# A change to a kernel

A Trainium2 kernel in Tile. Each change is traced through the code before it is run; then its result is given, and at the end why.

## The inputs

From the reference program:

~~~python
kernel_name = 'mk_recurrent_d1_jaxref_r4_cfdb0b'
_drawn_inputs = setup_inputs
def setup_inputs(seed: int=0):
    np.random.seed(seed)
    _w = jnp.asarray
    def _L0_attn_setup():
        import jax, jax.numpy as jnp
        import numpy as np
        B, T, D, H = (4, 512, 256, 16)
        HD = D // H
        def l2_norm(x, eps=1e-12):
            return x / jnp.maximum(jnp.linalg.norm(x, axis=-1, keepdims=True), eps)
        key = jax.random.key(seed)
        ks = jax.random.split(key, 11)
        std = 0.02
        w = lambda k, shape: jax.random.normal(k, shape, jnp.float32) * std
        return dict(x=jax.random.normal(ks[0], (B, T, D), jnp.float32), Wq=w(ks[1], (D, D)), Wk=w(ks[2], (D, D)), Wv=w(ks[3], (D, D)), Wgamma=w(ks[4], (D, H)), Wf1=w(ks[5], (D, HD)), Wf2=w(ks[6], (HD, D)), Wog1=w(ks[7], (D, HD)), Wog2=w(ks[8], (HD, D)), norm_w=jnp.ones((D,), jnp.float32), Wo=w(ks[9], (D, D)))
    _L0_attn_in = _L0_attn_setup()
    def _L0_ffn_setup():
        import jax, jax.numpy as jnp
        import numpy as np
        B, S, D = (2, 512, 256)
        E, K, DFF = (8, 2, 4 * 256)
        EPS_GATE = 1e-08
        EPS_LN = 1e-05
        key = jax.random.key(seed)
        ks = jax.random.split(key, 4)
        scaled = lambda k, shape, fan: jax.random.normal(k, shape, jnp.float32) / np.sqrt(fan).astype(np.float32)
        return {'x': jax.random.normal(ks[0], (B, S, D), jnp.float32), 'Wg': scaled(ks[1], (D, E), D), 'bg': jnp.zeros((E,), jnp.float32), 'W1': scaled(ks[2], (E, D, DFF), D), 'b1': jnp.zeros((E, DFF), jnp.float32), 'W2': scaled(ks[3], (E, DFF, D), DFF), 'b2': jnp.zeros((E, D), jnp.float32), 'gamma': jnp.ones((D,), jnp.float32), 'beta': jnp.zeros((D,), jnp.float32)}
    _L0_ffn_in = _L0_ffn_setup()
    _d = {'L0_attn_x': _L0_attn_in['x'], 'L0_attn_Wq': _L0_attn_in['Wq'], 'L0_attn_Wk': _L0_attn_in['Wk'], 'L0_attn_Wv': _L0_attn_in['Wv'], 'L0_attn_Wgamma': _L0_attn_in['Wgamma'], 'L0_attn_Wf1': _L0_attn_in['Wf1'], 'L0_attn_Wf2': _L0_attn_in['Wf2'], 'L0_attn_Wog1': _L0_attn_in['Wog1'], 'L0_attn_Wog2': _L0_attn_in['Wog2'], 'L0_attn_norm_w': _L0_attn_in['norm_w'], 'L0_attn_Wo': _L0_attn_in['Wo'], 'L0_ffn_Wg': _L0_ffn_in['Wg'], 'L0_ffn_bg': _L0_ffn_in['bg'], 'L0_ffn_W1': _L0_ffn_in['W1'], 'L0_ffn_b1': _L0_ffn_in['b1'], 'L0_ffn_W2': _L0_ffn_in['W2'], 'L0_ffn_b2': _L0_ffn_in['b2'], 'L0_ffn_gamma': _L0_ffn_in['gamma'], 'L0_ffn_beta': _L0_ffn_in['beta']}
    _x0 = _d['L0_attn_x']
    _d['L0_attn_x'] = jax.random.normal(jax.random.fold_in(jax.random.key(seed), 1), (8, 512, 256), dtype=_x0.dtype)
    del _x0
    return _d
def setup_inputs(seed=0):
    import zlib
    import numpy as np
    out = dict(_drawn_inputs(seed))
    spreads = {'L0_attn_norm_w': (1.0, 0.2),
     'L0_ffn_bg': (0.0, 0.1),
     'L0_ffn_b1': (0.0, 0.365),
     'L0_ffn_b2': (0.0, 0.1),
     'L0_ffn_gamma': (1.0, 0.2),
     'L0_ffn_beta': (0.0, 0.404)}
    factors = {'L0_attn_Wgamma': 8.0,
     'L0_attn_Wf1': 8.0,
     'L0_attn_Wf2': 8.0,
     'L0_attn_Wog1': 8.0,
     'L0_attn_Wog2': 8.0}
    for name, (base, spread) in spreads.items():
        noise = np.random.default_rng([zlib.crc32(name.encode()), seed]).standard_normal(out[name].shape)
        drawn = base * np.exp(spread * noise) if base else spread * noise
        out[name] = jnp.asarray(drawn.astype(out[name].dtype))
    for name, factor in factors.items():
        out[name] = (out[name] * factor).astype(out[name].dtype)
    return out
~~~

## The kernel

This version passes the check below. Parts that the changes do not touch are left out, as marked.

~~~python
from contextlib import ExitStack
from itertools import zip_longest
import concourse.bass as bass
import concourse.tile as tile
from concourse import mybir
from concourse.masks import make_identity
from concourse._compat import with_exitstack
F32 = mybir.dt.float32
I32 = mybir.dt.int32
AF = mybir.ActivationFunctionType
ALU = mybir.AluOpType
AX = mybir.AxisListType
PSUM = bass.MemoryType.PSUM
DRAM = bass.MemoryType.DRAM
# ... lines 15 to 20 stand in the diff
PART = 0.85
TS = 256
@with_exitstack
def recurrent_attn_moe_kernel(
    ctx: ExitStack,
    tc: tile.TileContext,
    x: bass.AP,
    Wq: bass.AP,
    Wk: bass.AP,
    Wv: bass.AP,
    Wgamma: bass.AP,
    Wf1: bass.AP,
    Wf2: bass.AP,
    Wog1: bass.AP,
    Wog2: bass.AP,
    norm_w: bass.AP,
    Wo: bass.AP,
    Wg: bass.AP,
    bg: bass.AP,
# ... lines 40 to 46 left out
):
    nc = tc.nc
    B, T, D = x.shape
    H = Wgamma.shape[1]
    HD = D // H
    E, _, DFF = W1.shape
    KD = D // P
    NF = DFF // P
    NTB = T // NB
    NP = B * NB // P
    NT = NTB * NP
    HP = P // HD
    SB = HB * HD
    NSB = P // SB
    NX = 2 * NT * P // TS + E - 1
    assert B * H == P and KD == 2 and 2 * NB == P and B * NB == 512 and NP == 4
    assert len(CS) == NTB and NSB <= 4 and 2 * SB <= P
    const = ctx.enter_context(tc.tile_pool(name="const", bufs=1))
    dram = ctx.enter_context(tc.tile_pool(name="dram", bufs=1, space=DRAM))
    ps_c = ctx.enter_context(tc.tile_pool(name="ps_c", bufs=1, space=PSUM))
    ps_p = ctx.enter_context(tc.tile_pool(name="ps_p", bufs=4, space=PSUM))
    def bank(name):
        return ps_p.tile([P, 512], F32, tag="ps", name=name)
    ident = const.tile([P, P], F32, name="ident")
    make_identity(nc, ident)
    eps = const.tile([P, 1], F32, name="eps")
    nc.gpsimd.memset(eps, 1e-5)
    ones = const.tile([P, P], F32, name="ones")
    nc.gpsimd.memset(ones, 1.0)
    upper = const.tile([P, P], F32, name="upper")
    nc.gpsimd.affine_select(
        upper, ones, pattern=[[1, P]], base=0, channel_multiplier=-1,
        compare_op=ALU.is_gt, fill=0.0,
    )
    heads = const.tile([P, HB], F32, name="heads")
    nc.vector.tensor_reduce(
        heads,
        ident.rearrange("p (s h k) -> p h s k", h=HB, k=HD),
# ... lines 85 to 98 stand in the diff
            (kt_d, [NB, P, HD], "kt"),
            (ro_d, [B // 2, 2 * C, NB // C, 2 * D], "ro"),
            (o_d, [NB, B, D], "o"),
            (att_d, [B // 2, P, D], "att"),
        ):
            to.append(dram.tile(shape, F32, name=f"{name}_{s}"))
    share = const.tile([P, 2, NT], F32, name="share")
# ... lines 106 to 113 stand in the diff
    gam_sb = const.tile([P, D], F32, name="gam_sb")
# ... lines 115 to 127 stand in the diff
    def load_weight(name, w, n):
        t = setup.tile([P, KD, n], F32, name=name, bufs=1)
# ... lines 130 to 136 stand in the diff
    def norm(s):
        xt = xn[:, s * NP : (s + 1) * NP]
        mv = setup.tile([P, NP, 2], F32, name="mv")
        for n in range(NP):
            st = setup.tile([P, 6], F32, name="st", bufs=4)
            nc.vector.bn_stats(st, xt[:, n])
            nc.vector.bn_aggr(mv[:, n], st)
        rstd = setup.tile([P, NP], F32, name="rstd")
        nc.scalar.activation(rstd, mv[:, :, 1], AF.Sqrt, bias=eps)
        nc.vector.reciprocal(rstd, rstd)
        for n in range(NP):
            nc.vector.tensor_scalar(
# ... lines 149 to 163 stand in the diff
    wq_sb = load_weight("wq_sb", Wq, D)
    wv_sb = load_weight("wv_sb", Wv, D)
# ... lines 166 to 173 stand in the diff
        for j in range(KD):
            pt = bank("pt")
            for n in range(NP):
                nc.tensor.transpose(
                    pt[:, n * P : (n + 1) * P], xn[:, s * NP + n, j * P : (j + 1) * P], ident
# ... lines 179 to 202 stand in the diff
            rows = dst.rearrange("(b h) k t -> h k b t", h=H)[piece * HP : (piece + 1) * HP]
# ... lines 204 to 234 stand in the diff
                for j in range(KD):
                    nc.tensor.matmul(
                        pv[:, k * D : (k + 1) * D],
                        xT[:, j, (n + k) * P : (n + k + 1) * P],
                        wv_sb[:, j],
                        start=(j == 0),
                        stop=(j == KD - 1),
                    )
            st = stage()
            nc.scalar.copy(st, pv)
            for bb in range(2):
                nc.scalar.dma_start(
                    v_d[s][n : n + 2, :, bb].rearrange("c t d -> t c d"),
                    st[bb * NB : (bb + 1) * NB].rearrange("p (c d) -> p c d", c=2),
                )
# ... lines 250 to 256 stand in the diff
    nc.tensor.transpose(pb[:, : E * NF], b1r, ident[: E * NF, : E * NF])
    nc.vector.tensor_copy(b1T, pb[:, : E * NF])
    def route(gp, wide, hot1, hot2, both):
        shape = [P, NT, E]
        sums = [both]
        step = 1
        while step < NT:
            t = gp.tile(shape, F32, tag="sums", name="sums", bufs=2)
            nc.vector.tensor_copy(t[:, :step], sums[-1][:, :step])
            nc.vector.tensor_tensor(
                t[:, step:], sums[-1][:, step:], sums[-1][:, : NT - step], ALU.add
            )
            sums.append(t)
            step *= 2
        upto = sums[-1]
        before = gp.tile(shape, F32, name="before")
# ... lines 273 to 280 left out
        whole = gp.tile([P, E], I32, name="whole")
# ... lines 282 to 296 left out
        base = gp.tile([P, E], F32, name="base")
# ... lines 298 to 306 left out
        for i, hot in enumerate((hot1, hot2)):
            at = gp.tile(shape, F32, tag="sums", name="at", bufs=2)
# ... lines 309 to 326 left out
        nc.gpsimd.iota(nth, [[P, NFREE]], base=0, channel_multiplier=1)
# ... lines 328 to 341 left out
        nc.vector.tensor_reduce(skipped, skip, AX.X, ALU.add)
        nc.vector.tensor_tensor(nthf, nthf, skipped, ALU.add)
        nc.vector.tensor_copy(free, nthf)
        first = gp.tile([P, NX], I32, name="first")
        nc.gpsimd.iota(first, [[TS, NX]], base=0, channel_multiplier=0)
        firstf = gp.tile([P, NX], F32, name="firstf")
        nc.vector.tensor_copy(firstf, first)
        tiles = [P, NX, E]
        past = gp.tile(tiles, F32, name="past")
        nc.vector.tensor_tensor(
            past,
            firstf.unsqueeze(2).to_broadcast(tiles),
            end.unsqueeze(1).to_broadcast(tiles),
            ALU.is_ge,
        )
        which = gp.tile([P, NX], F32, name="which")
# ... lines 358 to 368 stand in the diff
        nc.vector.tensor_copy(numberf, number)
        nc.vector.tensor_tensor(
            past,
            which.unsqueeze(2).to_broadcast(tiles),
            numberf.unsqueeze(1).to_broadcast(tiles),
            ALU.is_equal,
        )
        pick = [P, NX, NF, E]
        picked = gp.tile(pick, F32, name="picked")
        nc.vector.tensor_tensor(
            picked,
            past.unsqueeze(2).to_broadcast(pick),
            b1T.rearrange("p (e f) -> p f e", e=E).unsqueeze(1).to_broadcast(pick),
# ... lines 382 to 387 stand in the diff
            def wide(t):
                return t.unsqueeze(2).to_broadcast(shape)
            rank = gp.tile([P, E], F32, name="rank")
            for e in range(E):
                nc.gpsimd.memset(rank[:, e : e + 1], float(E - e))
            lg = gp.tile(shape, F32, name="lg")
            nc.vector.tensor_tensor(
                lg,
                pg[:, : NT * E].rearrange("p (n e) -> p n e", e=E),
                bg_sb.unsqueeze(1).to_broadcast(shape),
                ALU.add,
            )
            m = gp.tile([P, NT], F32, name="m")
            nc.vector.tensor_reduce(m, lg, AX.X, ALU.max)
            nc.vector.tensor_tensor(lg, lg, wide(m), ALU.subtract)
            w = gp.tile(shape, F32, name="w")
            nc.scalar.activation(w, lg, AF.Exp)
            tot = gp.tile([P, NT], F32, name="tot")
            nc.vector.tensor_reduce(tot, w, AX.X, ALU.add)
            nc.vector.reciprocal(tot, tot)
            nc.vector.tensor_tensor(w, w, wide(tot), ALU.mult)
            def first_of_largest(v, name):
                top = gp.tile([P, NT], F32, name=f"top{name}")
                nc.vector.tensor_reduce(top, v, AX.X, ALU.max)
                hot = gp.tile(shape, F32, name=f"hot{name}")
                nc.vector.tensor_tensor(hot, v, wide(top), ALU.is_equal)
                nc.vector.tensor_tensor(
                    hot, hot, rank.unsqueeze(1).to_broadcast(shape), ALU.mult
                )
                first = gp.tile([P, NT], F32, name=f"first{name}")
                nc.vector.tensor_reduce(first, hot, AX.X, ALU.max)
                nc.vector.tensor_tensor(hot, hot, wide(first), ALU.is_equal)
                return top, hot
            top1, hot1 = first_of_largest(w, "1")
            rest = gp.tile(shape, F32, name="rest")
            nc.vector.scalar_tensor_tensor(rest, hot1, -2.0, w, ALU.mult, ALU.add)
# ... lines 424 to 440 stand in the diff
                in_=what,
                in_offset=None,
            )
            tc.declare_no_dep(ins.ins, group="scatter", reason="no two have the same row")
            tc.add_to_no_dep_group("scatter", ins.ins)
    def op(size):
        return 0.08 + size / 960
    def fetch(s):
        raw = sp.tile([P, 3, HD, NB], F32, tag="raw", name="raw", bufs=1)
        nc.sync.dma_start(
            raw.rearrange("p n k t -> p n (k t)"), kqd_d[s].rearrange("n p k t -> p n (k t)")
        )
        g = sp.tile([P, NB], F32, name="g")
        nc.sync.dma_start(g, g_d[s])
        made[s] = raw, g
    def turn_keys(s):
        raw, g = made[s]
        X = sp.tile([P, 3, NB, HD], F32, name="X", bufs=1)
        for m in (0, 2, 1):
# ... lines 460 to 465 stand in the diff
        size = 1
        for m in shape:
            size *= m
        axes = "abcd"[: len(shape)]
        return t[:, :size].rearrange(
            f"p ({' '.join(axes)}) -> p {' '.join(axes)}", **dict(zip(axes, shape))
        )
    def paired(one, other):
        for a, b in zip_longest(one, other, fillvalue=None):
# ... lines 475 to 485 left out
    def fine(s):
        C = CS[s]
# ... lines 488 to 522 left out
        sums = []
        def reduce_one():
            if sums:
                to, pr = sums.pop(0)
# ... lines 527 to 557 left out
    def hand_over(s, l):
        C = CS[s]
        if l == C - 2:
            _, _, _, _, fq, pcs = made[s]
# ... lines 562 to 574 left out
    def solve(s, lo, hi, tag):
        C = CS[s]
# ... lines 577 to 588 left out
        def add(l):
# ... lines 590 to 592 left out
            if l == 1 and hi == NB // C:
                nc.sync.dma_start(
                    kt_d[s].rearrange("t p k -> p t k"),
                    made[s][2].rearrange("p c j w -> p (c j) w")[:, :, C:],
                )
                solved.append(s)
        for l in range(C - 1, 0, -1):
# ... lines 600 to 602 left out
            yield Do(cost, add, l)
    def fine_cost(s):
        C = CS[s]
        n = NB // C
        return (
            8 * op(NB * HD)
            + C * op(n * HD)
            + sum(5 * op(n * (i + 1) * HD) for i in range(C))
# ... lines 611 to 626 stand in the diff
        S = cp[0].tile([P, 4, 4, SB], F32, name="S")
        nc.vector.memset(S, 0.0)
        now["S"] = S
    def load_values(s, c):
        C = CS[s]
        VZ = vz[groups.index((s, c)) % 2]
        for q in range(4):
            nc.sync.dma_start(
                VZ[32 * q : 32 * q + C],
                v_d[s][q, c * C : (c + GC) * C].rearrange("(c i) b d -> i c (b d)", i=C),
            )
        now["values", s, c] = VZ
    def load_keys(s, c):
        C = CS[s]
        KT = cp[0].tile([P, 2 * D], F32, name="KT")
# ... lines 642 to 650 left out
    def by_state(s, c):
        C = CS[s]
        FA, PcF = made[s][:2]
        S = now["S"]
        for m in range(4):
            for q in range(4):
                for b in range(NSB):
                    lo = b * SB
# ... lines 659 to 676 left out
        for store in pending:
# ... lines 678 to 681 left out
    def add_v(s, c):
        C = CS[s]
# ... lines 684 to 695 left out
        def store():
            if 2 * C == 32:
                nc.gpsimd.dma_start(
                    ro_d[s].rearrange("q r c d -> (q r) c d")[:, c - 1 : c + 1], RO
                )
                return
            for q in range(4):
                nc.gpsimd.dma_start(
                    ro_d[s][q, :, c - 1 : c + 1], RO[32 * q : 32 * q + 2 * C]
                )
        if c % 2 == 1:
            pending.append(store)
        if c % GC == GC - 1:
            at = groups.index((s, c - GC + 1)) + 2
            if at < len(groups):
                load_values(*groups[at])
    def by_keys(s, c):
        C = CS[s]
        KT, ro = now["keys", s, c], now["ro"]
        for m in range(4):
            for q in range(4):
                for b in range(NSB):
                    lo = m * P + b * SB
# ... lines 719 to 725 left out
    def renew():
        S = cp[0].tile([P, 4, 4, SB], F32, name="S")
        for h in range(HB):
            at = slice(h * HD, (h + 1) * HD)
# ... lines 730 to 746 left out
        C = CS[s]
        if lo == 0:
            now["R", s] = cp[0].tile([P, C, NB // C, HD], F32, name="R", bufs=1)
        R = now["R", s]
# ... lines 751 to 760 left out
    def output(s, lo, hi, tag):
        C = CS[s]
        n = hi - lo
        Z = made[s][2][:, lo:hi]
        R = now["R", s][:, :, lo:hi]
# ... lines 766 to 778 left out
        def add(j):
            o = O[:, :, j:]
            nc.vector.tensor_tensor(o, o, kept.pop(j), ALU.add)
        def store():
            at = slice(lo * C, hi * C)
            nc.sync.dma_start(
                o_d[s][at].rearrange("t b (h v) -> (b h) t v", v=HD),
                O.rearrange("p c i v -> p (c i) v"),
            )
            if hi == NB // C:
                written.append(s)
        for j in range(C):
            cost = op(n * (C - j) * HD)
            yield Do(cost, product, j)
            if j:
                yield Do(cost, add, j)
        yield Do(0.0, store)
# ... lines 796 to 802 stand in the diff
            w1 = mp.tile([P, KD, DFF], F32, name="w1")
            nc.sync.dma_start(w1, W1[bass.ds(e, 1)].rearrange("o (j p) f -> p (o j) f", p=P))
            w2 = mp.tile([P, NF, D], F32, name="w2")
# ... lines 806 to 812 stand in the diff
            return xs
        def turn(xs):
            pt = bank("pt").rearrange("p (j t) -> p j t", j=KD)
            for j in range(KD):
                for n in range(TS // P):
                    nc.tensor.transpose(
                        pt[:, j, n * P : (n + 1) * P], xs[:, n, j * P : (j + 1) * P], ident
                    )
# ... lines 821 to 835 stand in the diff
                h = mp.tile([P, 2, TS], F32, name="h", bufs=6)
                hs.append(h)
                for k in range(2):
                    for j in range(KD):
                        nc.tensor.matmul(
                            ph[:, k],
                            w1[:, j, (f + k) * P : (f + k + 1) * P],
                            xT[:, j],
                            start=(j == 0),
                            stop=(j == KD - 1),
                        )
                for k in range(2):
                    nc.scalar.activation(
# ... lines 849 to 882 stand in the diff
    experts_cost = NX * (4 * 1.9 + 0.9 + 2 * 3.9)
    def moments(pool, t, i, mv):
        st = pool.tile([P, 6], F32, name="st_f", bufs=4)
        nc.vector.bn_stats(st, t)
        nc.vector.bn_aggr(mv[:, i], st)
    def deviation(pool, mv):
        r = pool.tile([P, 2, NP], F32, name="r", bufs=4)
# ... lines 890 to 892 left out
        nc.vector.scalar_tensor_tensor(r[:, 1], mv[:, :, 0], -1.0, r[:, 0], ALU.mult, ALU.mult)
        return r
    def normed(t, i, r):
        nc.scalar.activation(
            t, t, AF.Identity, bias=r[:, 1, i : i + 1], scale=r[:, 0, i : i + 1]
        )
    def attend(s):
        pool = cp[0]
        o = pool.tile([P, NP, D], F32, name="o_f", bufs=1)
        t = pool.tile([P, NP, D], F32, tag="t_f", name="by_state", bufs=1)
        for bb in range(2):
            at = slice(bb * NB, (bb + 1) * NB)
# ... lines 905 to 935 left out
        zT = pool.tile([P, NP, KD, P], F32, tag="t_f", name="zT", bufs=1)
        for i in range(0, NP, 2):
            pz = bank("pz").rearrange("p (n j t) -> p n j t", n=2, j=KD)
            for k in range(2):
                for j in range(KD):
                    nc.tensor.transpose(pz[:, k, j], o[:, i + k, j * P : (j + 1) * P], ident)
            nc.scalar.copy(zT[:, i : i + 2], pz)
            yield 1.0
        for i in range(0, NP, 2):
            po = bank("po").rearrange("p (n d) -> p n d", n=2)
            for k in range(2):
                for j in range(KD):
                    nc.tensor.matmul(
                        po[:, k], zT[:, i + k, j], wo_sb[:, j],
                        start=(j == 0), stop=(j == KD - 1),
                    )
            nc.scalar.copy(o[:, i : i + 2], po)
# ... lines 953 to 990 stand in the diff
        r = yield from deviation(fp, mv)
        for i in range(NP):
            normed(g[:, i], i, r)
        yield 1.0
        wide = [P, NP, D]
        nc.vector.tensor_tensor(g, g, gam_sb.unsqueeze(1).to_broadcast(wide), ALU.mult)
        yield 1.2
        nc.vector.tensor_tensor(g, g, bet_sb.unsqueeze(1).to_broadcast(wide), ALU.add)
        nc.scalar.activation(g, g, AF.Silu)
# ... lines 1000 to 1022 stand in the diff
    nw_sb = setup.tile([P, KD], F32, name="nw_sb", bufs=1)
    for j in range(KD):
        nc.sync.dma_start(nw_sb[:, j : j + 1], norm_w[j * P : (j + 1) * P].unsqueeze(1))
    for j in range(KD):
        nc.vector.tensor_scalar_mul(wo_sb[:, j], wo_sb[:, j], nw_sb[:, j : j + 1])
    WAIT = "nothing to do yet"
    class Work:
        def __init__(self, lanes):
            self.lanes = lanes
            self.queue = []
            self.credit = 0.0
            self.turn = 0
        def spend(self, share):
            self.credit += share
            waiting = 0
            while self.queue and self.credit > 0 and waiting < self.lanes:
                self.turn = (self.turn + 1) % min(self.lanes, len(self.queue))
                cost = next(self.queue[self.turn], None)
                if cost is None:
                    self.queue.pop(self.turn)
                elif cost is WAIT:
# ... lines 1044 to 1047 left out
            if not self.queue or waiting:
                self.credit = 0.0
    def both(share, other):
        for _ in range(8):
            inner.spend(share / 8)
            between.spend(share / 16)
            beside.spend(other / 8)
    late = ExitStack()
    def everything_else():
        for s in range(1, NTB):
            xT = transposed(s)
            yield 1.0
# ... lines 1060 to 1072 stand in the diff
        n = NB // CS[s]
        if s < 2:
            return paired(
                solve(s, 0, n // 2, "scratch_a"), solve(s, n // 2, n, "scratch_o")
            )
        return paired(
            solve(s, 0, n, "scratch_a"), output(s - 2, 0, NB // CS[s - 2], "scratch_o")
        )
    def attention():
        for s in range(NTB):
            while s not in written:
                yield WAIT
            yield from attend(s)
    def recurrence():
        for s in range(NTB):
            yield from fine(s)
            while s > 1 and (s - 2, 0) not in loaded:
                yield WAIT
            yield from with_output(s)
        s, n = NTB - 2, NB // CS[NTB - 2]
        while (s, 0) not in loaded:
# ... lines 1094 to 1098 left out
        while (s, 0) not in loaded:
# ... lines 1100 to 1106 left out
    def stretch(s):
        C = CS[s]
        n = NB // C
        while s not in solved:
# ... lines 1111 to 1115 left out
        for c in range(n):
# ... lines 1117 to 1131 left out
            if c == 1 and s and s < NTB - 1:
                load_output(s - 1, 0, NB // CS[s - 1])
            if s == NTB - 1 and c == n // 2:
                while s - 1 not in written:
                    inner.spend(1.0)
                load_output(s, 0, n // 2)
            both(0.1 * cost, 0.25 * per_chunk)
    fetch(0)
    turn_keys(0)
    inner.queue.append(recurrence())
    between.queue.append(attention())
    open_chain(ctx.enter_context(tc.tile_pool(name="chain", bufs=2)))
    cost = fine_cost(0)
    for _ in range(4):
        both(cost / 4, EARLY / 4)
    while 0 not in solved:
        inner.spend(1.0)
    begin_chain()
# ... lines 1150 to 1156 stand in the diff
    store_chunks()
    load_output(NTB - 1, n // 2, n)
    while inner.queue or beside.queue or between.queue:
        inner.spend(3.0)
        between.spend(3.0)
        beside.spend(3.0)
    late.close()
# ... lines 1164 to 1169 left out
def kernel(**inputs):
# ... lines 1171 to 1177 left out
    for name in _INS:
        a = _np.ascontiguousarray(inputs[name])
        arrays[f"in_{name}_dram"] = a
        args.append(nc.dram_tensor(f"in_{name}_dram", a.shape, _mybir.dt.from_np(a.dtype), kind="ExternalInput").ap())
    for i, (shape, dtype) in enumerate(_OUTS):
        dt = _mybir.dt.from_np(_np.dtype(dtype))
        args.append(nc.dram_tensor(f"out_{i}_dram", shape, dt, kind="ExternalOutput").ap())
# ... lines 1185 to 1189 left out
~~~

## The check

Each version is built for the chip and then run in the instruction-level simulator with its race detector on. The run must end, and the outputs must be finite and agree with the reference within bounds. A version can fail by a data race, a semaphore race, a deadlock, NaN or inf, wrong values, a read of memory that it has not written, or a refusal by the build. The simulator fills memory that was never written with NaN and refuses most reads of bytes that still belong to an earlier tile. Tile gives a tile its slot at its first write; tiles of one tag take their slots in the order in which the code first writes them, while other ready work may be reordered; a deadlock over slots is found when the kernel is built. The race detector takes semaphore waits and drains, with what follows from them, as order. Queue order serves between TensorE's matmuls and transposes, except in the row-tile case below; on another engine it does not order a compute instruction's write after an earlier compute instruction's read, whatever the distance. It also counts as data races, when nothing orders them, two engines on one PSUM bank and 32-partition quadrant, reads included; two matmuls from different row tiles of one tiling mode into one bank and quadrant; and two Pool instructions in which different Q7 cores both read or both write the same 16 partitions, the cores being counted from each operand's start partition. A wait on an engine's compute instruction covers its earlier compute instructions. Most reads of SBUF or PSUM bytes last written under another tensor's name are refused, padding included.

## Change 1, to the kernel above

~~~diff
--- before.py
+++ after.py
@@ -15,6 +15,7 @@
 P = 128
 NB = 64
 CS = [16, 16, 16, 16, 16, 16, 16, 16]
+GC = 2
 HB = 4
 EARLY = 50.0
 LEAD = 10.0
@@ -85,14 +86,16 @@
         AX.XY,
         ALU.add,
     )
-    xs_dram = dram.tile([NX * TS, D], F32, name="xs_dram")
-    y_dram = dram.tile([NX * TS, D], F32, name="y_dram")
-    kqd_d, g_d, og_d, v_d, fq_d, pc_d, kt_d, ro_d, o_d, att_d = ([] for _ in range(10))
+    DX = D + 2
+    xs_dram = dram.tile([NX * TS, DX], F32, name="xs_dram")
+    y_dram = dram.tile([NT * P + P, D], F32, name="y_dram")
+    kqd_d, g_d, og_d, f1_d, v_d, fq_d, pc_d, kt_d, ro_d, o_d, att_d = ([] for _ in range(11))
     for s, C in enumerate(CS):
         for to, shape, name in (
             (kqd_d, [3, P, HD, NB], "kqd"),
             (g_d, [P, NB], "g"),
             (og_d, [HD, B * NB], "og"),
+            (f1_d, [HD, B * NB], "f1"),
             (v_d, [B // 2, NB, 2, D], "v"),
             (fq_d, [P, HD, 2 * NB], "fq"),
             (pc_d, [P, HD, NB // C], "pc"),
@@ -106,8 +109,6 @@
     slot = const.tile([P, 2, NT], I32, name="slot")
     free = const.tile([P, NX * TS // P - 2 * NT], I32, name="free")
     owner = const.tile([P, NX], I32, name="owner")
-    owned = const.tile([P, NX], F32, name="owned")
-    b2_sb = const.tile([E, D], F32, name="b2_sb")
     bias = const.tile([P, NX, NF], F32, name="bias")
     wo_sb = const.tile([P, KD, D], F32, name="wo_sb")
     wog2_sb = const.tile([HD, D], F32, name="wog2_sb")
@@ -115,13 +116,20 @@
     bet_sb = const.tile([P, D], F32, name="bet_sb")
     bg_sb = const.tile([P, E], F32, name="bg_sb")
     sp = ctx.enter_context(tc.tile_pool(name="inner", bufs=2))
+    vz = []
+    for i in range(2):
+        t = sp.tile([P, GC, 2 * D], F32, name=f"vz{i}", bufs=1)
+        nc.gpsimd.memset(t, 0.0)
+        vz.append(t)
     PC = ps_c.tile([P, 4, 4, P], F32, name="PC")
     nc.vector.memset(PC, 0.0)
     def rows_of(ap, s, bb):
         return ap.rearrange("(c bb) t d -> bb t c d", bb=2)[bb, s * NB : (s + 1) * NB]
     prologue = ctx.enter_context(ExitStack())
     tokens = prologue.enter_context(tc.tile_pool(name="tokens", bufs=1, side="right"))
-    xn = tokens.tile([P, NT, D], F32, name="xn")
+    rows = tokens.tile([P, NT, DX], F32, name="rows")
+    xn = rows[:, :, :D]
+    nc.gpsimd.iota(rows[:, :, D].bitcast(I32), [[P, NT]], base=0, channel_multiplier=1)
     b1T = tokens.tile([P, E * NF], F32, name="b1T")
     projecting = ExitStack()
     setup = projecting.enter_context(tc.tile_pool(name="setup", bufs=2, side="right"))
@@ -130,7 +138,7 @@
         nc.sync.dma_start(t, w.rearrange("(j p) n -> p j n", p=P))
         return t
     def load_tokens(s):
-        for bb, queue in enumerate((nc.sync, nc.scalar)):
+        for bb, queue in enumerate((nc.gpsimd if s % 2 else nc.sync, nc.scalar)):
             queue.dma_start(
                 xn[bb * NB : (bb + 1) * NB, s * NP : (s + 1) * NP], rows_of(x, s, bb)
             )
@@ -149,15 +157,16 @@
                 xt[:, n], xt[:, n], mv[:, n, 0:1], rstd[:, n : n + 1],
                 ALU.subtract, ALU.mult,
             )
-    wfg_sb = setup.tile([P, KD, 64 + HD], F32, name="wfg_sb", bufs=1)
+    FG = 96 + E
+    wfg_sb = setup.tile([P, KD, FG], F32, name="wfg_sb", bufs=1)
     nc.gpsimd.memset(wfg_sb, 0.0)
-    wg_sb = load_weight("wg_sb", Wg, E)
-    for s in range(NTB):
+    load_tokens(0)
+    for lo, n, w in ((0, HD, Wf1), (32, H, Wgamma), (64, HD, Wog1), (96, E, Wg)):
+        nc.sync.dma_start(
+            wfg_sb[:, :, lo : lo + n], w.rearrange("(j p) n -> p j n", p=P)
+        )
+    for s in range(1, NTB):
         load_tokens(s)
-    for lo, w in ((0, Wf1), (32, Wgamma), (64, Wog1)):
-        nc.sync.dma_start(
-            wfg_sb[:, :, lo : lo + HD], w.rearrange("(j p) n -> p j n", p=P)
-        )
     wf2_sb = setup.tile([HD, D], F32, name="wf2_sb", bufs=1)
     nc.sync.dma_start(wf2_sb, Wf2)
     wk_sb = load_weight("wk_sb", Wk, D)
@@ -166,8 +175,19 @@
     nc.sync.dma_start(bg_sb, bg.partition_broadcast(P))
     b1r = setup.tile([E * NF, P], F32, name="b1r", bufs=1)
     nc.sync.dma_start(b1r, b1.rearrange("e (f p) -> (e f) p", p=P))
-    zero = const.tile([P, D], F32, name="zero")
+    gating = ExitStack()
+    gp = gating.enter_context(tc.tile_pool(name="gate", bufs=1))
+    b2_sb = gp.tile([P, 4, D], F32, name="b2_sb")
+    nc.gpsimd.memset(b2_sb, 0.0)
+    for q in range(4):
+        for n in range(4):
+            lo = 32 * q + E * n
+            nc.gpsimd.dma_start(b2_sb[lo : lo + E, n], b2)
+    zero = const.tile([P, DX], F32, name="zero")
     nc.gpsimd.memset(zero, 0.0)
+    nc.gpsimd.iota(
+        zero[:, D : D + 1].bitcast(I32), [[1, 1]], base=NT * P, channel_multiplier=1
+    )
     pg = bank("pg")
     def transposed(s):
         xT = setup.tile([P, KD, B * NB], F32, name="xT")
@@ -179,24 +199,30 @@
                 )
             nc.scalar.copy(xT[:, j], pt)
         return xT
-    def logits(s, xT):
+    def project_by(w, xT, lo, hi):
+        pp = bank("pp")
+        for j in range(KD):
+            nc.tensor.matmul(
+                pp[: hi - lo], w[:, j, lo:hi], xT[:, j], start=(j == 0), stop=(j == KD - 1)
+            )
+        return pp
+    def narrow(s, xT):
+        pfg = project_by(wfg_sb, xT, 0, FG)
+        gs = setup.tile([FG, B * NB], F32, name="gs", bufs=2)
+        nc.scalar.copy(gs, pfg[:FG])
         for n in range(NP):
-            for j in range(KD):
-                nc.tensor.matmul(
-                    pg[:, (s * NP + n) * E : (s * NP + n + 1) * E],
-                    xT[:, j, n * P : (n + 1) * P],
-                    wg_sb[:, j],
-                    start=(j == 0),
-                    stop=(j == KD - 1),
-                )
+            nc.tensor.transpose(
+                pg[:, (s * NP + n) * E : (s * NP + n + 1) * E],
+                gs[96:FG, n * P : (n + 1) * P],
+                ident[96:FG, 96:FG],
+            )
+        for lo, to in ((0, f1_d), (64, og_d)):
+            nc.scalar.dma_start(to[s], gs[lo : lo + HD])
+        nc.scalar.dma_start(
+            g_d[s].rearrange("(b h) t -> h b t", h=H),
+            gs[32 : 32 + H].rearrange("p (b t) -> p b t", b=B),
+        )
     def project(s, xT):
-        def project_by(w, lo, hi):
-            pp = bank("pp")
-            for j in range(KD):
-                nc.tensor.matmul(
-                    pp[: hi - lo], w[:, j, lo:hi], xT[:, j], start=(j == 0), stop=(j == KD - 1)
-                )
-            return pp
         def stage():
             return setup.tile([P, B * NB], F32, tag="stage", name="st_p", bufs=3)
         def spread(dst, piece, src):
@@ -204,31 +230,22 @@
             nc.sync.dma_start(
                 rows.rearrange("h k b t -> (h k) b t"), src.rearrange("p (b t) -> p b t", b=B)
             )
-        pfg = project_by(wfg_sb, 0, 64 + HD)
-        gs = setup.tile([64 + HD, B * NB], F32, name="gs", bufs=1)
-        f1 = gs[:HD]
-        nc.scalar.copy(f1, pfg[:HD])
-        nc.scalar.activation(gs[32 : 32 + H], pfg[32 : 32 + H], AF.Sigmoid)
-        nc.scalar.copy(gs[64:], pfg[64 : 64 + HD])
-        nc.sync.dma_start(
-            g_d[s].rearrange("(b h) t -> h b t", h=H),
-            gs[32 : 32 + H].rearrange("p (b t) -> p b t", b=B),
-        )
-        nc.sync.dma_start(og_d[s], gs[64:])
+        f1 = setup.tile([HD, B * NB], F32, name="f1", bufs=1)
+        nc.sync.dma_start(f1, f1_d[s])
+        for n, w in ((0, wk_sb), (1, wq_sb)):
+            for i in range(KD):
+                pp = project_by(w, xT, i * P, (i + 1) * P)
+                st = stage()
+                nc.scalar.activation(st, pp, AF.Silu)
+                spread(kqd_d[s][n], i, st)
+                yield 1.8
         for i in range(KD):
             pd = bank("pd")
             nc.tensor.matmul(pd, wf2_sb[:, i * P : (i + 1) * P], f1, start=True, stop=True)
             st = stage()
             nc.scalar.activation(st, pd, AF.Sigmoid)
             spread(kqd_d[s][2], i, st)
-        yield 3.5
-        for n, w in ((0, wk_sb), (1, wq_sb)):
-            for i in range(KD):
-                pp = project_by(w, i * P, (i + 1) * P)
-                st = stage()
-                nc.scalar.activation(st, pp, AF.Silu)
-                spread(kqd_d[s][n], i, st)
-                yield 1.8
+        yield 1.8
         for n in range(0, NP, 2):
             pv = bank("pv")
             for k in range(2):
@@ -250,7 +267,7 @@
             yield 1.8
     for s in range(NTB):
         norm(s)
-        logits(s, transposed(s))
+        narrow(s, transposed(s))
     for _ in project(0, transposed(0)):
         pass
     pb = bank("pb")
@@ -358,11 +375,6 @@
         nc.vector.tensor_reduce(which, past, AX.X, ALU.add)
         nc.vector.tensor_scalar_min(which, which, float(E - 1))
         nc.vector.tensor_copy(owner, which)
-        lane = gp.tile([P, 1], I32, name="lane")
-        nc.gpsimd.iota(lane, [[1, 1]], base=0, channel_multiplier=1)
-        lanef = gp.tile([P, 1], F32, name="lanef")
-        nc.vector.tensor_copy(lanef, lane)
-        nc.vector.tensor_scalar(owned, which, lanef, None, ALU.is_equal)
         number = gp.tile([P, E], I32, name="number")
         nc.gpsimd.iota(number, [[1, E]], base=0, channel_multiplier=0)
         numberf = gp.tile([P, E], F32, name="numberf")
@@ -382,6 +394,31 @@
             ALU.mult,
         )
         nc.vector.tensor_reduce(bias, picked, AX.X, ALU.add)
+    def start_sums(gp, cw):
+        nb = P // E
+        cwT = gp.tile([P, NT // nb, P], F32, name="cwT")
+        pc = bank("pc").rearrange("p (m t) -> p m t", t=P)
+        for m in range(NT // nb):
+            nc.tensor.transpose(
+                pc[:, m], cw[:, m * nb : (m + 1) * nb].rearrange("p n e -> p (n e)"), ident
+            )
+        nc.vector.tensor_copy(cwT, pc[:, : NT // nb])
+        for m in range(NT // nb):
+            for q in range(4):
+                at = slice(32 * q, 32 * q + 32)
+                for k in range(0, 4, 2):
+                    pb2 = bank("pb2")
+                    nc.tensor.matmul(
+                        pb2, cwT[at, m], b2_sb[at, k : k + 2].rearrange("p n d -> p (n d)"),
+                        start=True, stop=True,
+                    )
+                    st = setup.tile([P, B * NB], F32, tag="stage", name="st_b", bufs=3)
+                    nc.vector.tensor_copy(st, pb2)
+                    n = m * nb + 4 * q + k
+                    nc.sync.dma_start(
+                        y_dram[n * P : (n + 2) * P].rearrange("(n p) d -> p n d", p=P),
+                        st.rearrange("p (n d) -> p n d", n=2),
+                    )
     def gate(gp, pg):
         if True:
             shape = [P, NT, E]
@@ -424,17 +461,25 @@
             top2, hot2 = first_of_largest(rest, "2")
             cw = gp.tile(shape, F32, name="cw")
             nc.vector.tensor_tensor(cw, hot1, hot2, ALU.add)
-            route(gp, wide, hot1, hot2, cw)
             den = gp.tile([P, NT], F32, name="den")
             nc.vector.tensor_tensor(den, top1, top2, ALU.add)
             nc.vector.tensor_scalar_add(den, den, 1e-8)
             nc.vector.reciprocal(den, den)
             nc.vector.tensor_tensor(share[:, 0], top1, den, ALU.mult)
             nc.vector.tensor_tensor(share[:, 1], top2, den, ALU.mult)
+            nc.vector.tensor_copy(rows[:, :, D + 1], share[:, 0])
+            route(gp, wide, hot1, hot2, cw)
+            nc.vector.tensor_tensor(hot1, hot1, wide(share[:, 0]), ALU.mult)
+            nc.vector.tensor_tensor(hot2, hot2, wide(share[:, 1]), ALU.mult)
+            nc.vector.tensor_tensor(hot1, hot1, hot2, ALU.add)
+            start_sums(gp, hot1)
     def scatter():
-        moves = [(slot[:, i, n : n + 1], xn[:, n]) for n in range(NT) for i in range(2)]
+        moves = [(slot[:, 0, n : n + 1], rows[:, n]) for n in range(NT)]
         moves += [(free[:, n : n + 1], zero) for n in range(free.shape[1])]
-        for to, what in moves:
+        moves += [(slot[:, 1, n : n + 1], rows[:, n]) for n in range(NT)]
+        for m, (to, what) in enumerate(moves):
+            if m == len(moves) - NT:
+                nc.gpsimd.tensor_copy(rows[:, :, D + 1], share[:, 1])
             ins = nc.gpsimd.indirect_dma_start(
                 out=xs_dram[:, :],
                 out_offset=bass.IndirectOffsetOnAxis(ap=to, axis=0),
@@ -460,6 +505,7 @@
             nc.scalar.copy(X[:, m], raw[:, m].rearrange("p k t -> p t k"))
         sq = scratch([NB, HD], "scratch_q", NB * HD)
         nc.scalar.activation(sq, X[:, 0], AF.Square)
+        nc.scalar.activation(g, g, AF.Sigmoid)
         made[s] = X, g, sq
     def scratch(shape, tag, room):
         t = sp.tile([P, room], F32, tag=tag, name=tag, bufs=1)
@@ -611,16 +657,11 @@
             + sum(2 * op(n * l * (C + HD - l)) for l in range(1, C))
         )
     made, solved = {}, []
-    GC = 2
-    vz, cp, pending = [], [], []
+    cp, pending = [], []
     now = {}
     groups = [(s, c) for s, C in enumerate(CS) for c in range(0, NB // C, GC)]
     def open_chain(pool):
         cp.append(pool)
-        for i in range(2):
-            t = pool.tile([P, GC, 2 * D], F32, name=f"vz{i}", bufs=1)
-            nc.vector.memset(t, 0.0)
-            vz.append(t)
         for s, c in groups[:2]:
             load_values(s, c)
     def begin_chain():
@@ -796,7 +837,7 @@
     def output_cost(s):
         C = CS[s]
         return sum(2 * op(NB // C * i * HD) for i in range(1, C)) + op(NB * HD)
-    written, loaded, attended, done = [], [], [], []
+    written, loaded, attended = [], [], []
     def experts(mp):
         def load_weights(t):
             e = nc.sync.value_load(owner[0:1, t : t + 1], min_val=0, max_val=E - 1)
@@ -806,7 +847,7 @@
             nc.sync.dma_start(w2, W2[bass.ds(e, 1)].rearrange("o (f p) d -> p (o f) d", p=P))
             return w1, w2
         def load_rows(t):
-            xs = mp.tile([P, TS // P, D], F32, name="xs")
+            xs = mp.tile([P, TS // P, DX], F32, name="xs", bufs=4)
             nc.sync.dma_start(
                 xs, xs_dram[t * TS : (t + 1) * TS].rearrange("(n p) d -> p n d", p=P)
             )
@@ -821,15 +862,22 @@
             xT = mp.tile([P, KD, TS], F32, name="xT_s")
             nc.scalar.copy(xT, pt)
             return xT
-        def store(t, y):
-            nc.gpsimd.dma_start(
-                y_dram[t * TS : (t + 1) * TS].rearrange("(n p) d -> p n d", p=P), y
-            )
-        xs, nxt = load_rows(0), load_rows(1)
+        def add_to_sums(xs, n, y):
+            nc.gpsimd.indirect_dma_start(
+                out=y_dram[:, :],
+                out_offset=bass.IndirectOffsetOnAxis(
+                    ap=xs[:, n, D : D + 1].bitcast(I32), axis=0
+                ),
+                in_=y,
+                in_offset=None,
+                compute_op=ALU.add,
+            )
+        now_xs, nxt = load_rows(0), load_rows(1)
         w1, w2 = load_weights(0)
-        xT = turn(xs)
+        xT = turn(now_xs)
         yield 0.9
         for t in range(NX):
+            xs = now_xs
             hs = []
             for f in range(0, NF, 2):
                 ph = bank("ph").rearrange("p (k t) -> p k t", k=2)
@@ -849,34 +897,27 @@
                         h[:, k], ph[:, k], AF.Gelu, bias=bias[:, t, f + k : f + k + 1]
                     )
                 if f == 0:
-                    xs, nxt = nxt, load_rows(t + 2) if t + 2 < NX else None
+                    now_xs, nxt = nxt, load_rows(t + 2) if t + 2 < NX else None
                     ahead = load_weights(t + 1) if t + 1 < NX else None
                 yield 1.9
             if t + 1 < NX:
-                xT = turn(xs)
+                xT = turn(now_xs)
                 yield 0.9
-            py = bank("py").rearrange("p (n d) -> p n d", d=D)
             for n in range(TS // P):
-                nc.tensor.matmul(
-                    py[:, n],
-                    owned[:E, t : t + 1].to_broadcast([E, P]),
-                    b2_sb,
-                    start=True,
-                    stop=False,
-                )
+                py = bank("py")[:, :D]
                 for f in range(NF):
                     nc.tensor.matmul(
-                        py[:, n],
+                        py,
                         hs[f // 2][:, f % 2, n * P : (n + 1) * P],
                         w2[:, f],
-                        start=False,
+                        start=(f == 0),
                         stop=(f == NF - 1),
                     )
+                y = mp.tile([P, D], F32, name="y", bufs=4)
+                nc.scalar.activation(y, py, AF.Identity, scale=xs[:, n, D + 1 : DX])
+                add_to_sums(xs, n, y)
                 if n == 0:
                     yield 3.9
-            y = mp.tile([P, TS // P, D], F32, name="y")
-            nc.scalar.copy(y, py)
-            store(t, y)
             if ahead:
                 w1, w2 = ahead
             yield 3.9
@@ -953,38 +994,15 @@
             yield 2.0
         nc.gpsimd.dma_start(att_d[s].rearrange("n p d -> p n d"), o)
         attended.append(s)
-    def gather(fp, s):
-        g = fp.tile([P, NP, D], F32, name="g", bufs=4)
-        y = fp.tile([P, NP, D], F32, name="y2")
-        for i in range(NP):
-            n = s * NP + i
-            for k, to in enumerate((g, y)):
-                nc.gpsimd.indirect_dma_start(
-                    out=to[:, i],
-                    out_offset=None,
-                    in_=y_dram[:, :],
-                    in_offset=bass.IndirectOffsetOnAxis(ap=slot[:, k, n : n + 1], axis=0),
-                )
-        return g, y
-    def finish(fp, s, ahead):
-        while s not in ahead:
-            yield WAIT
-        g, y = ahead.pop(s)
+    def fetch_sums(fp, s):
+        g = fp.tile([P, NP, D], F32, name="g", bufs=NTB)
+        nc.sync.dma_start(
+            g,
+            y_dram[s * NP * P : (s + 1) * NP * P].rearrange("(n p) d -> p n d", p=P),
+        )
+        return g
+    def finish(fp, s, g):
         mv = fp.tile([P, NP, 2], F32, name="mv_g", bufs=4)
-        for i in range(NP):
-            n = s * NP + i
-            nc.scalar.activation(g[:, i], g[:, i], AF.Identity, scale=share[:, 0, n : n + 1])
-        yield 1.0
-        for i in range(NP):
-            n = s * NP + i
-            nc.vector.scalar_tensor_tensor(
-                g[:, i], y[:, i], share[:, 1, n : n + 1], g[:, i], ALU.mult, ALU.add
-            )
-        yield 1.9
-        while s - 2 >= len(done):
-            yield WAIT
-        if s + 2 < NTB:
-            ahead[s + 2] = gather(fp, s + 2)
         for i in range(NP):
             moments(fp, g[:, i], i, mv)
         yield 2.5
@@ -1000,23 +1018,19 @@
         yield 1.2
         while s not in attended:
             yield WAIT
-        att = fp.tile([P, NP, D], F32, name="att_f")
+        att = fp.tile([P, NP, D], F32, name="att_f", bufs=3)
         nc.sync.dma_start(att, att_d[s].rearrange("n p d -> p n d"))
-        xt = fp.tile([P, NP, D], F32, name="xt_f")
-        for bb in range(2):
-            nc.sync.dma_start(xt[bb * NB : (bb + 1) * NB], rows_of(x, s, bb))
         yield 1.0
         nc.vector.tensor_tensor(g, g, att, ALU.mult)
         yield 1.2
-        nc.vector.tensor_tensor(xt, xt, g, ALU.add)
         for bb in range(2):
-            nc.gpsimd.dma_start(rows_of(out, s, bb), xt[bb * NB : (bb + 1) * NB])
-        done.append(s)
-    with tc.tile_pool(name="gate", bufs=1) as gp:
-        gate(gp, pg)
+            nc.gpsimd.dma_start(
+                rows_of(out, s, bb), g[bb * NB : (bb + 1) * NB], accum_op=ALU.add
+            )
+    gate(gp, pg)
+    gating.close()
     scatter()
     nc.sync.dma_start(wog2_sb, Wog2)
-    nc.sync.dma_start(b2_sb, b2)
     nc.sync.dma_start(gam_sb, gamma.partition_broadcast(P))
     nc.sync.dma_start(bet_sb, beta.partition_broadcast(P))
     nc.sync.dma_start(wo_sb, Wo.rearrange("(j p) n -> p j n", p=P))
@@ -1060,13 +1074,15 @@
             yield from project(s, xT)
         projecting.close()
         prologue.close()
+        for b in range(B):
+            nc.sync.dma_start(out[b], x[b])
         with tc.tile_pool(name="moe", bufs=2, side="right") as mp:
             yield from experts(mp)
         fp = late.enter_context(tc.tile_pool(name="fin", bufs=2, side="right"))
-        ahead = {s: gather(fp, s) for s in range(2)}
+        sums = [fetch_sums(fp, s) for s in range(NTB)]
         yield 1.0
         for s in range(NTB):
-            beside.queue.append(finish(fp, s, ahead))
+            beside.queue.append(finish(fp, s, sums[s]))
     inner, beside, between = Work(1), Work(4), Work(1)
     beside.queue.append(everything_else())
     def with_output(s):
@@ -1150,7 +1166,7 @@
     inner.spend(LEAD)
     for c in range(2):
         load_keys(0, c)
-    per_chunk = (7 * 15.3 + experts_cost - EARLY) / (PART * sum(NB // C for C in CS))
+    per_chunk = (7 * 12.8 + experts_cost - EARLY) / (PART * sum(NB // C for C in CS))
     for s in range(NTB):
         stretch(s)
     n = NB // CS[NTB - 1]
~~~

### Trace

1. The diff, in order.
 - `GC` moves to module level.
 - `xs_dram` becomes [9984, 258]; `y_dram` shrinks to [NT*P + P, D] = [4224, 256]; `f1_d` is new.
 - `owned` and the const `b2_sb` go; `vz` moves to the `inner` pool with Pool memsets.
 - `rows` [P, 32, 258] holds `xn`, a token number and a share.
 - `wfg_sb` gains the gate weights at columns 96..103; the load queues change.
 - The `gate` pool opens early with a replicated `b2_sb`; `zero` gains a row number.
 - `narrow` replaces `logits`, and the sigmoid of g moves to `turn_keys`.
 - `start_sums` writes `y_dram`; `scatter` is reordered and rewrites `rows[:, :, D + 1]`.
 - `experts` scales by share and accumulates into `y_dram` by indirect DMA.
 - `gather` becomes `fetch_sums`; `out` is preloaded with x and accumulated into.

2. Constants: NTB = 8, NP = 4, NT = 32, NX = 2*32*128/256 + 7 = 39, NX*TS = 9984. `free` has 78 - 64 = 14 columns, so 1792 padding rows exist besides 8192 routed ones.

3. Is `narrow` legal? `pfg[:FG]` is 104 partitions by 512 fp32, one bank. The memset zeroes the gap columns, so the copy reads only written values. The transposes take `gs[96:FG]`, 8 rows from partition 96, with `ident[96:FG, 96:FG]`; the output is [128, 8] at columns (4s+n)*8 of `pg`. All of them use row tile 96, so no second row tile of that mode meets this bank. Nothing accumulates there, so bit clearing by `first_mm` loses nothing. The last trip, s=7 n=3, ends at column 256, inside the bank.

4. Is g used before its sigmoid? `fetch` loads the raw value and `turn_keys` applies Sigmoid in place before it rewrites `made[s]`. `og_d` was raw before as well. `f1_d[s]` is written by `narrow` for every s and read in `project` under the same DRAM tile, which Tile orders. These values agree with the old ones.

5. Are the routed rows complete? Column D comes from the iota, value 128n + p, and column D+1 from `tensor_copy(rows[:, :, D + 1], share[:, 0])` before `scatter`. The moves are 32 first choices, 14 zero pads, then 32 second choices. At m = 46 `nc.gpsimd.tensor_copy` overwrites column D+1. Could it overtake the earlier scatters? The no-dep group names only the scatters; the copy is outside it, so Tile orders its write after their reads and the last 32 reads after it. SBUF to SBUF suits Pool.

6. `start_sums`: nb = 16, m is 0 or 1. For m=0, q=0, k=0 the stationary operand is rows 0..31, blocks 0..3 times 8 experts. `b2_sb[8n : 8n+8, n]` holds b2 and the rest is zero, so output block k receives only its own weights. At m=1, q=3, k=2, n = 16+12+2 = 30 and rows 3840..4095 are written. Could row tiles share a bank? Each `pb2` is its own tile, and a slot returns only after the vector copy has read it. The writes cover y_dram rows 0..4095 and stop there.

7. `route` still gets unscaled `hot1`, `hot2` and `cw`; the scaling follows it. The weights are share0 and share1, matching the per-row scale. Sum over experts of share*(hW2 + b2) equals the old mixture, the bias part now preloaded.

8. Expert loop. `load_rows(0)`, `load_rows(1)`; at t=0 `load_rows(2)`; at t=38 nothing. `xs` now lives until its adds: tiles t, t+1, t+2 are live, below bufs=4, so no slot cycle. `turn(now_xs)` uses t+1 while `xs` keeps t. `scale=xs[:, n, D + 1 : DX]` is [P, 1], a legal pointer. Each `py` is a separate bank of 256 columns, with `start=(f == 0)`.

9. Are indices unique inside one add? The Trainium skill's DMA page says that a repeated destination index in one DMA keeps only one addend. A token's two experts are distinct, so a 128-row chunk of one expert names each token once. Pads take number 4096 + p, and `nth` starts as 128n + p, so up to 128 consecutive free slots have distinct p. That closes duplicates.

10. Two adds meeting on one row? The same page warns that an accumulate reads its destination and writes later, with nothing held between. Each add names `y_dram[:, :]` and stands in no no-dep group, so Tile serialises them, after the `start_sums` stores and before `fetch_sums`.

11. Who wrote the bytes that the add reads? The destinations are 0..4095 for tokens and 4096..4223 for pads, since `zero` carries `base=NT * P`. Step 6 covers 0..4095 only. The printed lines that touch `y_dram` are the `start_sums` store, the add and `fetch_sums`; none sets rows 4096..4223 first, and the old lines kept out of the diff cannot rely on its new layout. The first add of a chunk with padding therefore reads destination rows never written. The multiplier is 0, since `zero[:, D + 1]` is 0, yet 0 added to a NaN fill is NaN. With 1792 pads this happens on every schedule.

12. Does that NaN reach the output? `fetch_sums` reads rows s*512..s*512+511, at most 4095. The pad rows are not read into an output, so a test of outputs alone would not see them; the read itself remains.

13. `out`: `nc.sync.dma_start(out[b], x[b])` then `accum_op=ALU.add` from Pool, which the skill's DMA page allows for SWDGE. The order depends on Tile following `out`, a DRAM argument rather than a pool tile; its dependency tracking is said to cover accesses generally, so this is a lesser doubt. The values x + g*att match the former sum.

14. Space: `setup` grows by 2 KiB for `gs` and 2 KiB for `f1`, `xs` by about 4 KiB after `setup` closes. `vz` only changes pools alongside the chain. The total cannot be formed from the printed lines.

15. Forecast: routing, sums, banks and slots close. The fault that every schedule meets is the accumulate into rows 4096..4223 of `y_dram`, read before any write. The chance of passing rests on the simulator judging outputs alone, because these rows stay out of them. A read of unwritten memory is the likelier end, with NaN on the way as its near neighbour, and ordering on `out` is second.

Verdict before the run: it reads memory that it has not written, or goes out of bounds (chance of passing: 46 in 100).

### Result

The version passed the check. It also gave the right result on a Trainium2 chip.

## Why change 1 passed

A near version failed with a data race:

~~~text
RaceCondition: Single-core race (core 0)
READ(y_dram_80) without proper synchronization with prior op WRITE(y_dram_80) that updates DMASW1_49 to 192, but this READ only waited on DMASW1_49 >= 176. Both are SDMA packets (numbered per (queue, engine) ring, over the whole run, in the order their producers registered them): prior is packet #89 on SWDGE queue 0 (qPoolDynamic) engine 0; current is packet #90 on SWDGE queue 0 (qPoolDynamic) engine 0: same ring (engine 0), but no packet from #89 up to (not including) #90 carries DMB, and a bit on the later packet itself orders nothing before it. Remedy: DMB on the earlier packet (or one betw [cut]
[cut]
~~~

From that version to this one (the hunks that bear on the fault; 19 others are left out):

~~~diff
--- before.py
+++ after.py
@@ -860,18 +863,14 @@
             nc.scalar.copy(xT, pt)
             return xT
-        def add_to_sums(t, xs, y):
-            for n in range(TS // P):
-                ins = nc.gpsimd.indirect_dma_start(
-                    out=y_dram[:, :],
-                    out_offset=bass.IndirectOffsetOnAxis(
-                        ap=xs[:, n, D : D + 1].bitcast(I32), axis=0
-                    ),
-                    in_=y[:, n],
-                    in_offset=None,
-                    compute_op=ALU.add,
-                )
-                group = f"sums_{t}"
-                tc.declare_no_dep(ins.ins, group=group, reason="one expert, no token twice")
-                tc.add_to_no_dep_group(group, ins.ins)
+        def add_to_sums(xs, n, y):
+            nc.gpsimd.indirect_dma_start(
+                out=y_dram[:, :],
+                out_offset=bass.IndirectOffsetOnAxis(
+                    ap=xs[:, n, D : D + 1].bitcast(I32), axis=0
+                ),
+                in_=y,
+                in_offset=None,
+                compute_op=ALU.add,
+            )
         now_xs, nxt = load_rows(0), load_rows(1)
         w1, w2 = load_weights(0)
@@ -915,10 +914,9 @@
                         stop=(f == NF - 1),
                     )
+                y = mp.tile([P, D], F32, name="y", bufs=4)
+                nc.scalar.activation(y, py, AF.Identity, scale=xs[:, n, D + 1 : DX])
+                add_to_sums(xs, n, y)
                 if n == 0:
                     yield 3.9
-            y = mp.tile([P, TS // P, D], F32, name="y")
-            for n in range(TS // P):
-                nc.scalar.activation(y[:, n], py[:, n], AF.Identity, scale=xs[:, n, D + 1 : DX])
-            add_to_sums(t, xs, y)
             if ahead:
                 w1, w2 = ahead
~~~

The easiest place to break is `add_to_sums`, because 39 tiles times 2 chunks accumulate into the same `y_dram`. By the Trainium skill's DMA page, an accumulate reads its destination and writes it later. Another write landing in between is lost, and one queue gives no order. A semaphore wait does.

Each add here names `out=y_dram[:, :]` and is in no no-dep group, so Tile makes it wait for the add before it.

The near version put both adds of a tile in `group = f"sums_{t}"`, "one expert, no token twice". Its message fits. The READ waited for `DMASW1_49 >= 176` while the prior WRITE raises it to 192, one step of 16 short. The pair is likely n = 0 and n = 1 of one tile, which the message does not name.

The reason given holds for tokens but not for padding. Padding carries 4096 + p, so free slots 128 apart share a row. A tile of more than 128 pads can therefore name one row in both adds. Whether the detector compared rows or whole tensors is not shown.

Token rows 0..4095 start from the `start_sums` stores. Within one add, 128 consecutive free slots have distinct p, which meets the page's rule on unique indices.

The trace in hindsight. Step 11 went wrong as a verdict. That no printed line writes rows 4096..4223 before the first add is right. It then assumed that an accumulate's own read of such DRAM bytes is refused, or that a NaN there counts, "on every schedule". The run shows that the check accepted it. Its stated wording alone did not settle that point.

Step 12 held the better evidence: `fetch_sums` reads `y_dram[s * NP * P : (s + 1) * NP * P]`, at most row 4095. What an add does for a pad touches only a row in 4096..4223, so nothing from it reaches an output. Step 15 nevertheless ranked the pad rows first, as a fault that every schedule meets, though it left a chance of 46 in 100 that only outputs are judged.

Step 10 had the decisive protection right, though it gave it a few lines. Step 9 proved pads distinct only inside one add. It did not note that slots 128 apart repeat a row, which makes step 10's order necessary for them.

The second fault named, order on `out`, did not appear: the version passed, and on the chip gave the right result.

To carry over. When accumulating indirect DMAs share a destination, check that no no-dep group frees two that can name one row, padding rows included. For float32 DRAM rows never initialised that accumulating DMAs add to, as here, follow whether anything else reads them before calling them fatal.
